# Hot-node attention weights: the source factor moves from scaled message rows into the weights, built by ScalarE in a PSUM bank, with matching changes to semaphores, aliases and buffers

A Trainium2 kernel in raw Bass, reviewed for correctness before it was run.

## The reference

~~~python
import numpy as np
import jax
import jax.numpy as jnp
def _softmax(x, axis=-1):
    return jax.nn.softmax(x, axis=axis)
def _gelu(x):
    return jax.nn.gelu(x, approximate=True)
def _silu(x):
    return jax.nn.silu(x)
def _sigmoid(x):
    return jax.nn.sigmoid(x)
def _layernorm(x, axis=-1, eps=1e-05):
    m = jnp.mean(x, axis=axis, keepdims=True)
    v = jnp.var(x, axis=axis, keepdims=True)
    return (x - m) / jnp.sqrt(v + eps)
def _scatter_add(tgt, idx, src, axis=0):
    return tgt.at[idx].add(src)
def _segment_sum(src, seg, n):
    return jax.ops.segment_sum(src, seg, n)
kernel_name = 'mk_gnn_resnorm_d1_gnn_r8_da2d11'
def setup_inputs(seed: int=0):
    np.random.seed(seed)
    _w = jnp.asarray
    def _rec_inputs():
        import jax
        import jax.numpy as jnp
        _gk = jax.random.key(seed)
        x = -0.000202 + 1 * jax.random.normal(jax.random.fold_in(_gk, 1), (6250, 128), jnp.float32)
        src = jax.random.randint(jax.random.fold_in(_gk, 2), (100000,), 0, 6250, jnp.int32)
        dst = jnp.minimum((6250 * jax.random.uniform(jax.random.fold_in(_gk, 3), (100000,)) ** 2.0).astype(jnp.int32), 49999)
        _o = jnp.argsort(dst, stable=True)
        src = src[_o]
        dst = dst[_o]
        return (x, src, dst)
    x, src, dst = _rec_inputs()
    def _L0_gnn_setup():
        import jax, jax.numpy as jnp
        import numpy as np
        N_NODES, N_EDGES = (6250, 100000)
        NODE_D, MSG_D, OUT_D = (128, 128, 128)
        def _linear_params(key, d_in, d_out):
            kw, _ = jax.random.split(key)
            W = jax.random.normal(kw, (d_in, d_out), jnp.float32) * np.float32(1.0 / np.sqrt(d_in))
            b = jnp.zeros((d_out,), jnp.float32)
            return (W, b)
        key = jax.random.key(seed)
        ks = jax.random.split(key, 12)
        node_features = jax.random.normal(ks[0], (N_NODES, NODE_D), jnp.float32)
        src = jax.random.randint(ks[1], (N_EDGES,), 0, N_NODES, dtype=jnp.int32)
        dst = jax.random.randint(ks[2], (N_EDGES,), 0, N_NODES, dtype=jnp.int32)
        W_msg_1, b_msg_1 = _linear_params(ks[3], NODE_D, MSG_D)
        W_msg_2, b_msg_2 = _linear_params(ks[4], MSG_D, MSG_D)
        W_msg_3, b_msg_3 = _linear_params(ks[5], MSG_D, MSG_D)
        W_att_1, b_att_1 = _linear_params(ks[6], 2 * NODE_D, 1)
        W_att_2, b_att_2 = _linear_params(ks[7], 2 * NODE_D, 1)
        W_att_3, b_att_3 = _linear_params(ks[8], 2 * NODE_D, 1)
        W_c1, b_c1 = _linear_params(ks[9], MSG_D + NODE_D, OUT_D)
        W_c2, b_c2 = _linear_params(ks[10], OUT_D, OUT_D)
        return {'node_features': node_features, 'src': src, 'dst': dst, 'W_msg_1': W_msg_1, 'b_msg_1': b_msg_1, 'W_msg_2': W_msg_2, 'b_msg_2': b_msg_2, 'W_msg_3': W_msg_3, 'b_msg_3': b_msg_3, 'W_att_1': W_att_1, 'b_att_1': b_att_1, 'W_att_2': W_att_2, 'b_att_2': b_att_2, 'W_att_3': W_att_3, 'b_att_3': b_att_3, 'W_c1': W_c1, 'b_c1': b_c1, 'W_c2': W_c2, 'b_c2': b_c2}
    _L0_gnn_all = _L0_gnn_setup()
    _L0_gnn_in = {k: v for k, v in _L0_gnn_all.items() if k in ('W_msg_1', 'b_msg_1', 'W_msg_2', 'b_msg_2', 'W_msg_3', 'b_msg_3', 'W_att_1', 'b_att_1', 'W_att_2', 'b_att_2', 'W_att_3', 'b_att_3', 'W_c1', 'b_c1', 'W_c2', 'b_c2')}
    del _L0_gnn_all
    return {'x': x, 'src': src, 'dst': dst, 'L0_gnn_W_msg_1': _L0_gnn_in['W_msg_1'], 'L0_gnn_b_msg_1': _L0_gnn_in['b_msg_1'], 'L0_gnn_W_msg_2': _L0_gnn_in['W_msg_2'], 'L0_gnn_b_msg_2': _L0_gnn_in['b_msg_2'], 'L0_gnn_W_msg_3': _L0_gnn_in['W_msg_3'], 'L0_gnn_b_msg_3': _L0_gnn_in['b_msg_3'], 'L0_gnn_W_att_1': _L0_gnn_in['W_att_1'], 'L0_gnn_b_att_1': _L0_gnn_in['b_att_1'], 'L0_gnn_W_att_2': _L0_gnn_in['W_att_2'], 'L0_gnn_b_att_2': _L0_gnn_in['b_att_2'], 'L0_gnn_W_att_3': _L0_gnn_in['W_att_3'], 'L0_gnn_b_att_3': _L0_gnn_in['b_att_3'], 'L0_gnn_W_c1': _L0_gnn_in['W_c1'], 'L0_gnn_b_c1': _L0_gnn_in['b_c1'], 'L0_gnn_W_c2': _L0_gnn_in['W_c2'], 'L0_gnn_b_c2': _L0_gnn_in['b_c2']}
def reference(x, src, dst, L0_gnn_W_msg_1, L0_gnn_b_msg_1, L0_gnn_W_msg_2, L0_gnn_b_msg_2, L0_gnn_W_msg_3, L0_gnn_b_msg_3, L0_gnn_W_att_1, L0_gnn_b_att_1, L0_gnn_W_att_2, L0_gnn_b_att_2, L0_gnn_W_att_3, L0_gnn_b_att_3, L0_gnn_W_c1, L0_gnn_b_c1, L0_gnn_W_c2, L0_gnn_b_c2):
    import jax
    import jax.numpy as jnp
    def _L0_gnn_ref(node_features, src, dst, W_msg_1, b_msg_1, W_msg_2, b_msg_2, W_msg_3, b_msg_3, W_att_1, b_att_1, W_att_2, b_att_2, W_att_3, b_att_3, W_c1, b_c1, W_c2, b_c2):
        import jax, jax.numpy as jnp
        import numpy as np
        N_NODES, N_EDGES = (6250, 100000)
        NODE_D, MSG_D, OUT_D = (128, 128, 128)
        def _linear_params(key, d_in, d_out):
            kw, _ = jax.random.split(key)
            W = jax.random.normal(kw, (d_in, d_out), jnp.float32) * np.float32(1.0 / np.sqrt(d_in))
            b = jnp.zeros((d_out,), jnp.float32)
            return (W, b)
        h = node_features
        N = h.shape[0]
        hs = h[src]
        hd = h[dst]
        e = jnp.concatenate([hs, hd], axis=1)
        a1 = jnp.exp(jax.nn.relu(e @ W_att_1 + b_att_1))
        a2 = jnp.exp(jax.nn.relu(e @ W_att_2 + b_att_2))
        a3 = jnp.exp(jax.nn.relu(e @ W_att_3 + b_att_3))
        att1 = jax.ops.segment_sum(a1, dst, num_segments=N)
        att2 = jax.ops.segment_sum(a2, dst, num_segments=N)
        att3 = jax.ops.segment_sum(a3, dst, num_segments=N)
        avg_a = (a1 / att1[dst] + a2 / att2[dst] + a3 / att3[dst]) / 3.0
        m = avg_a * jax.nn.relu(jax.nn.relu(jax.nn.relu(hs @ W_msg_1 + b_msg_1) @ W_msg_2 + b_msg_2) @ W_msg_3 + b_msg_3)
        deg = jax.ops.segment_sum(jnp.ones((src.shape[0], 1), h.dtype), dst, num_segments=N)
        h_neigh = jax.ops.segment_sum(m, dst, num_segments=N) / jnp.maximum(deg, 1.0)
        hc = jnp.concatenate([h, h_neigh], axis=1)
        out = jax.nn.relu(hc @ W_c1 + b_c1) @ W_c2 + b_c2
        return out
    x = _layernorm(x + _L0_gnn_ref(x, src, dst, L0_gnn_W_msg_1, L0_gnn_b_msg_1, L0_gnn_W_msg_2, L0_gnn_b_msg_2, L0_gnn_W_msg_3, L0_gnn_b_msg_3, L0_gnn_W_att_1, L0_gnn_b_att_1, L0_gnn_W_att_2, L0_gnn_b_att_2, L0_gnn_W_att_3, L0_gnn_b_att_3, L0_gnn_W_c1, L0_gnn_b_c1, L0_gnn_W_c2, L0_gnn_b_c2), axis=-1)
    return x
_drawn_inputs = setup_inputs
def setup_inputs(seed=0):
    import zlib
    import numpy as np
    out = dict(_drawn_inputs(seed))
    spreads = {'L0_gnn_b_msg_1': (0.0, 0.8),
     'L0_gnn_b_msg_2': (0.0, 2.0),
     'L0_gnn_b_msg_3': (0.0, 2.0),
     'L0_gnn_b_c1': (0.0, 0.395),
     'L0_gnn_b_c2': (0.0, 0.305)}
    factors = {'L0_gnn_W_msg_1': 8.0,
     'L0_gnn_W_msg_2': 7.931,
     'L0_gnn_W_msg_3': 4.98,
     'L0_gnn_W_att_1': 8.0,
     'L0_gnn_W_att_2': 8.0,
     'L0_gnn_W_att_3': 8.0}
    for name, (base, spread) in spreads.items():
        noise = np.random.default_rng([zlib.crc32(name.encode()), seed]).standard_normal(out[name].shape)
        drawn = base * np.exp(spread * noise) if base else spread * noise
        out[name] = jnp.asarray(drawn.astype(out[name].dtype))
    for name, factor in factors.items():
        out[name] = (out[name] * factor).astype(out[name].dtype)
    return out
~~~

## The kernel before

This version passed the check below.

Parts that the change does not touch are left out, as marked.

~~~python
import itertools
import math
import numpy as np
import concourse.bass as bass
import concourse.mybir as mybir
from contextlib import ExitStack
P = 128
HEADS = 3
WIN = 48
TILES = 2
GROUP = TILES * P
ROW = P + HEADS
CHUNK = 4
COLS = CHUNK * P
UNIT = 8
DONE = float(1 << 20)
FAR = 64.0
BEYOND = 4096.0
PARTS = 3 * HEADS
CELL = 32
SUMS_AT = 64
FLT_MAX = 3.4028234663852886e38
EPS = 1e-5
DOWN = 2.0 ** 64
REACH = 40.0
HOT = 3
HOT_GROUPS = 94
HOT_WIDTHS = (6, 9, 10)
PAIRS = 4
RING = 12
TWO, THREE = 2, 3
AHEAD = 3
NEAR = 6
Q_RING = 5
REGS = 16
EARLY = 10
EARLY_FROM, EARLY_EVERY = 3, 2
# ... lines 38 to 54 left out
def gnn_program(nc, x, x_t, src, dst, w_first, w_rest, b_rows, table, hot_table, near_table, q_table, early_table, ok_table, out,
                n_edges):
    f32, bf16, i32 = mybir.dt.float32, mybir.dt.bfloat16, mybir.dt.int32
    ALU, ACT, AX = mybir.AluOpType, mybir.ActivationFunctionType, mybir.AxisListType.X
# ... lines 59 to 81 left out
    COUNT_STEPS = -(-n_hot // PAIRS)
    HOT_AT = COUNT_STEPS + 2
    LONG = COUNT_STEPS
# ... lines 85 to 98 left out
    def nodes_of(c):
        return min(COLS, n_nodes - c * COLS)
    def block_nodes(i):
        return min(P, n_nodes - i * P)
    def tile_edges(g, h):
        return min(P, n_edges - g * GROUP - h * P)
    ctx = ExitStack()
    with ctx:
        def sb(name, shape, dt=f32):
            return ctx.enter_context(nc.sbuf_tensor(name, shape, dt))
        def sem(name):
            return ctx.enter_context(nc.semaphore(name))
# ... lines 111 to 139 left out
        hot_cols = max(HOT_WIDTHS) * n_blocks
        columns_i = counts_flat[:, :].bitcast(i32)[:, 0:hot_cols]
        LOGITS = 2 * HEADS
        per_node = sb("per_node", [P, n_blocks, LOGITS])
        powers = sb("powers", [P, n_blocks, LOGITS])
        ok_part = sb("ok_part", [P, 1])
        ok_col = sb("ok_col", [P, 1])
        wide_first = sb("wide_first", [P, n_rows])
        per_node_flat = per_node[:, :, :].rearrange("p b j -> p (b j)")
        inverse = per_node_flat[:, 0:n_blocks * HEADS].rearrange("p (b k) -> p b k", k=HEADS)
        ok_all = per_node_flat[:, n_blocks * HEADS:n_blocks * HEADS + P]
        assert n_blocks * HEADS + P <= n_blocks * LOGITS
        parts = sb("parts", [P, n_blocks + 1, PARTS], bf16)
        within = parts[:, :, :].rearrange("p b q -> p (b q)")[:, 0:n_blocks * LOGITS].rearrange(
            "p (b j) -> p b j", j=LOGITS)
        assert n_blocks * LOGITS <= (n_blocks + 1) * PARTS
        zero_col = sb("zero_col", [P, 1])
        one_col = sb("one_col", [P, 1])
        eps_col = sb("eps_col", [P, 1])
        down_col = sb("down_col", [P, 1])
        refine = sb("refine", [P, CHUNK])
        less_col = sb("less_col", [P, 1])
        less_col_i = sb("less_col_i", [P, 1], i32)
        n_hot_w = HEADS * hot_nodes
        FIN = max(6 * COLS, THREE * n_hot_w)
        fin = sb("fin", [P, FIN])
        x_fin = fin[:, 0:2 * COLS].rearrange("p (j i f) -> p j i f", j=2, f=P)
        y_fin = fin[:, 2 * COLS:4 * COLS].rearrange("p (j i f) -> p j i f", j=2, f=P)
# ... lines 168 to 177 left out
        HOT_RING = PAIRS * TILES
# ... lines 179 to 191 left out
        at_index += max(HOT_WIDTHS)
        same = fin[:, at_index:at_index + GROUP // 2].bitcast(bf16)
        at_index += GROUP // 2
        first_w = fin[:, at_index:at_index + P + 2]
        w1, b1, b2 = first_w[:, 0:P], first_w[:, P:P + 1], first_w[:, P + 1:P + 2]
        assert at_index + P + 2 <= FIN and 2 * n_ids <= at_index
        w2 = logits_or_x[:, n_ids:n_ids + P]
        assert n_ids + P <= HEADS * hot_nodes
        hot_wt = fin[:, 0:THREE * n_hot_w].rearrange("p (j k d) -> p j k d", j=THREE, k=HEADS)
        shared = sb("shared", [P, TWO * HEADS * (P + 1)])
        hot_scaled = shared[:, :].rearrange("p (j k f) -> p j k f", j=TWO, k=HEADS)
        n_out = HOT * HEADS * (P + 1)
        assert n_out <= FIN - 2 * 2 * COLS
        hot_out = fin[:, FIN - n_out:FIN].rearrange("p (h k f) -> p h k f", h=HOT, k=HEADS)
        ids_i = fin[:, 0:n_ids].bitcast(i32).rearrange("p (r e) -> p r e", e=GROUP)
        dist_near = fin[:, 0:n_ids // 2].bitcast(bf16).rearrange("p (r e) -> p r e", e=GROUP)
        dist = fin[:, n_ids:2 * n_ids].rearrange("p (r e) -> p r e", e=GROUP)
        assert n_ids // 2 <= n_lo and 2 * n_ids <= n_lo + n_comb
        dst_left = sb("dst_left", [P, n_rows, GROUP])
        src_t = sb("src_t", [P, TILES, n_groups], i32)
# ... lines 212 to 218 left out
        WORK = 9632
# ... lines 220 to 232 left out
        bank = [ctx.enter_context(nc.psum_tensor(f"bank{i}", [P, 512], f32)) for i in range(8)]
# ... lines 234 to 236 left out
        T_RING = 5
# ... lines 238 to 247 left out
        ACT_WORDS, POOL_FIRST = 1000, 2000
# ... lines 249 to 282 left out
        SPLIT_STEPS = 5
# ... lines 284 to 296 left out
        DIST_STEPS = 4
        ROW_STEPS = 3
# ... lines 299 to 321 left out
        with Straight(nc) as block:
            @block.sync
            def _(sp):
# ... lines 325 to 338 left out
                STORE_AT = {0: [0], 1: [1], 3: [2], 4: [3], 5: [4], 7: [5], 8: [6], 10: [7], n_chunks - 1: [8, 9]}
# ... lines 340 to 363 left out
            def _(act):
# ... lines 365 to 370 left out
                for s in range(n_chunks + 3):
                    if s < n_chunks:
# ... lines 373 to 381 left out
                        act.activation(h1[:, c % 2, 0:n], bank[L1_BANKS[c % 2]][:, 0:n], ACT.Relu,
                                       bias=b1[:, 0:1]).then_inc(s_h1, 1)
                    if 0 <= s - 3 < n_chunks:
                        d = s - 3
                        nb, m = blocks_of(d), min(nodes_of(d), P)
                        act.wait_ge(s_msg, d + 1)
                        act.activation(rows[0:m, d % THREE, 0:nb, 0:P], rows[0:m, d % THREE, 0:nb, 0:P],
                                       ACT.Relu).then_inc(s_row, 1)
                for a, b in late_pieces:
                    act.copy(acc_flat[:, a:b], zero_col[:, 0:1].to_broadcast([P, b - a])).then_inc(s_zero, 1)
            @block.vector
            def _(dve):
                chain = chained(dve, s_cdve)
                dve.wait_ge(s_const, 5)
                chain(dve.tensor_copy(less_col[:, :], less_col_i[:, :]))
                chain(dve.tensor_copy(columns[:, :], columns_i[:, 0:n_columns]))
                dve.tensor_copy(iota16[:, :], columns_i[:, :]).then_inc(s_counts, 1)
                dve.memset(parts[:, n_blocks, :], 0.0)
                dve.memset(one_col[:, :], 1.0)
                dve.memset(eps_col[:, :], EPS / DOWN)
                dve.memset(down_col[:, :], -0.5 * math.log(DOWN))
                for g in range(0, n_rows * P, CELL):
                    of = slice(g % P, g % P + CELL), slice(g // P, g // P + 1)
                    colder = max(g, min(n_hot, g + CELL - 1))
                    dve.memset(wide[of], float(width_of(min(colder, n_groups - 1))))
                    dve.memset(cap[of], float(n_nodes))
                chain(dve.memset(per_node[:, :, :], 0.0))
                for g in range(0, n_hot, CELL):
                    of = slice(g, min(g + CELL, n_hot)), slice(0, 1)
# ... lines 411 to 420 left out
                for s in range(n_chunks + 2):
                    if s < n_chunks:
# ... lines 423 to 428 left out
                        dve.tensor_scalar(h2[:, c % 2, 0:n], bank[L2_BANKS[c % 2]][:, 0:n], b2[:, 0:1], 0.0,
                                          ALU.add, ALU.max).then_inc(s_h2, 1)
                    if s == 0:
                        dve.wait_ge(s_wu, 32)
# ... lines 433 to 436 left out
                    if 0 <= s - 1 < n_chunks:
# ... lines 438 to 445 left out
                        dve.tensor_tensor(per_node[0:m, mine, :], logits,
                                          b_logit[0:m, :].unsqueeze(1).to_broadcast([m, nb, LOGITS]),
                                          ALU.add).then_inc(s_pq, 1)
                        dve.tensor_tensor(rows[0:m, d % THREE, 0:nb, 0:P],
                                          bank[L3_BANK + d % 2][0:m, 0:nb * P].rearrange(
                                              "p (i f) -> p i f", f=P),
                                          b3_all[0:m, :].unsqueeze(1).to_broadcast([m, nb, P]),
                                          ALU.add).then_inc(s_msg, 1)
                    for d in splits_at(s):
                        dve.wait_ge(s_pq, d + 1)
# ... lines 456 to 537 left out
        BLOCKS = 4
        hot_block, at = area(at, BLOCKS, 1 + ROW)
        assert at <= WORK
        Q_BANKS, SUM_BANKS, EXP_BANK, SIDE_BANKS = (1, 3), (0, 2), 4, (5, 6, 7)
        assert HOT * P <= HEADS * P and (HEADS + 1) * P <= 512
        assert columns_most + UNIT * PARTS <= 512
        LEFT_STEPS, LEFT_PE, LEFT_END = (0, 15, 16, 17), 18, 19
        assert LEFT_END < HOT_AT - 4 and LEFT_PE * PAIRS < n_hot
        ONES_AT = max(LEFT_END, early_units[-1])
        assert ONES_AT < HOT_AT - 2
        COUNT_BANKS = SIDE_BANKS + (EXP_BANK,)
        FOUR = len(COUNT_BANKS)
        LEFT_FREE = (LEFT_PE + 1) * PAIRS - FOUR + 1
        LEFT_NEXT = (LEFT_PE + 1) * PAIRS
        LEFT_BANK = COUNT_BANKS[LEFT_NEXT % FOUR]
        hot_end = HOT_AT + n_blocks + 2
        HOT_ADDED = 3
        BOUND_AT, POWER_AT, OK_AT = 1, 2, 10
        BOUND_STEPS, OK_STEPS = 3, 5
        assert OK_AT < LEFT_STEPS[1] and OK_AT < HOT_AT // 2
        INDEX_STEPS = 5 + len(range(0, n_hot, CELL))
        edges = [0, CELL, SUMS_AT, n_hot]
        assert HOT_WIDTHS[0] <= HOT_WIDTHS[1] <= HOT_WIDTHS[2] and SUMS_AT == 2 * CELL
        tally_parts = [(slice(0, n_hot), d) for d in range(HOT_WIDTHS[0])]
        tally_parts += [(slice(a, b), d) for j, (a, b) in enumerate(zip(edges, edges[1:]))
                        for d in range(HOT_WIDTHS[0], HOT_WIDTHS[j])]
        assert LEFT_STEPS[0] + len(tally_parts) < LEFT_STEPS[1]
        sizes = [CHUNK] * (n_blocks // CHUNK - 1)
# ... lines 566 to 568 left out
        FINAL_EVERY, FINAL_STEPS = (4, 3), 8
        LAST, LAST_FROM = len(finals) - 1, 2
        A, B, C = LAST - 3, LAST - 2, LAST - 1
# ... lines 572 to 576 left out
        U = len(first_order)
# ... lines 578 to 591 left out
        LATE_AT = U - 20
# ... lines 593 to 696 left out
        ADDED = HEADS - 1
# ... lines 698 to 707 left out
                pieces.append((ring[:, c % 2, at:at + whole, :],
                               of[b * P:(b + whole) * P, :].rearrange("(i p) f -> p i f", p=P)))
            if whole < nb:
                left = n_nodes - (b + whole) * P
                pieces.append((ring[0:left, c % 2, at + whole, :], of[(b + whole) * P:n_nodes, :]))
            return pieces
        x_late = shared[:, 0:sum(nb for _, nb in finals[B:]) * P].rearrange("p (i f) -> p i f", f=P)
        late_at = [sum(finals[d][1] for d in range(B, c)) for c in range(B, LAST + 1)]
        n_late = sum(finals[c][1] for c in range(B, LAST + 1))
        assert n_late * P <= TWO * HEADS * (P + 1)
        def x_of(c):
            nb = finals[c][1]
            if c >= B:
                return x_late[:, late_at[c - B]:late_at[c - B] + nb, :]
            return x_fin[:, c % 2, first_slot(c):first_slot(c) + nb, :]
        def late_bias(dve):
            dve.wait_ge(s_wu, 32)
            dve.wait_ge(s_xl, 32)
            here = x_late[:, 0:n_late, :]
            dve.tensor_tensor(here, here, bc2_all[:, :].unsqueeze(1).to_broadcast([P, n_late, P]),
                              ALU.add).then_inc(s_fxl, 1)
        def pieces_to(c):
            return sum(len(rows_of_final(d, x_fin, x)) for d in range(c + 1) if line(d) == line(c))
        def final_pe(pe, c, step, summed):
            b, nb = finals[c]
            at = first_slot(c)
            FIRST_BANK, SECOND_BANK, THIRD_BANK = final_banks(c)
            if step == 0:
                if c == 0:
                    pe.wait_ge(s_wu, 32)
                if summed is not None:
                    if c == 0:
                        pe.wait_ge(s_ha, 2 * HOT)
                    pe.wait_ge(s_acc, summed)
                if 1 <= c < LAST:
# ... lines 743 to 778 left out
        FINAL_Y, FINAL_FIT = 3, 5
        def final_act(act, c, step):
            nb, two, at = finals[c][1], c % 2, first_slot(c)
            mine = slice(at, at + nb)
            FIRST_BANK, SECOND_BANK, THIRD_BANK = final_banks(c)
# ... lines 784 to 815 left out
        def final_dve(dve, c, step):
            nb, two, at = finals[c][1], c % 2, first_slot(c)
            mine = slice(at, at + nb)
            FIRST_BANK, SECOND_BANK, THIRD_BANK = final_banks(c)
# ... lines 820 to 924 left out
        def edge_pass(first):
# ... lines 926 to 999 left out
            def one_hot_ready(eng, i):
                if by_dve(i):
                    eng.wait_ge(s_eq, made_by(i + 1, True))
                else:
                    eng.wait_ge(s_hot, made_by(i + 1, False))
            def window_registers(eng, end=n_groups, most=lambda g: n_nodes, from_row=win_row):
                regs = {}
# ... lines 1007 to 1015 left out
            with Straight(nc) if first else nc.Block() as block:
# ... lines 1017 to 1037 left out
                def _(sp):
# ... lines 1039 to 1045 left out
                    window = window_registers(sp, most=lambda g: P * (n_blocks + 1) - 1, from_row=q_row)
                    def load_q(i):
                        if i >= Q_RING:
                            sp.wait_ge(s_q, i - Q_RING + 1)
                        for j, g in enumerate(order[i]):
                            sp.dma_start(q_eye[:, slot(i, j), 0:PARTS],
                                         q_table[bass.ds(window(g), WIN, step=n_blocks + 1), :]).then_inc(s_qw[i % Q_RING], 16)
                    def load_block(b):
                        if b >= BLOCKS:
                            sp.wait_ge(s_hr, HEADS * (b - BLOCKS + 1))
                        m = block_nodes(b)
                        if b == 0:
                            sp.wait_ge(s_ones, 1)
                            for j in range(THREE):
                                sp.wait_ge(s_tab[j], 16 * len(range(j, n_chunks, THREE)))
                        sp.dma_start(hot_block[0:m, b % BLOCKS, 1:1 + ROW],
                                     table[b * P:b * P + m, :]).then_inc(s_hb[b % BLOCKS], 16)
                    def load_early(k):
                        if k == 0:
                            for j in range(THREE):
                                sp.wait_ge(s_kept[j], 16 * len(range(j, EARLY, THREE)))
                        else:
                            sp.wait_ge(s_e3, k)
                        sp.dma_start(early_h, early_table[k * P:(k + 1) * P, :]).then_inc(s_ein, 16)
                    load, load_late, load_behind, store, stored = final_sp(sp)
# ... lines 1071 to 1085 left out
                    HOT_STORES = HOT_AT // 2
                    loaded = full
                    for at in range(-AHEAD, n_steps):
# ... lines 1089 to 1095 left out
                        if first and at == POWER_AT:
                            sp.wait_ge(s_bound, BOUND_STEPS)
                            sp.dma_start(column(ok_table[:]), ok_part[:, :]).then_inc(s_okw, 16)
                        if first and at == POWER_AT + 2:
                            sp.wait_ge(s_okw, 16)
                            sp.dma_start(ok_all, ok_table[:].partition_broadcast(P)).then_inc(s_okr, 16)
                        if first and HOT_STORES <= at < HOT_STORES + HEADS:
                            k = at - HOT_STORES
                            if k == 0:
                                sp.wait_ge(s_power, 1)
                            for h in range(HOT):
                                to = (k * HOT + h) * P
                                sp.dma_start(column(hot_table[to:to + P]),
                                             powers[:, h, HEADS + k:HEADS + k + 1]).then_inc(s_hl, 16)
                        if first and at == HOT_AT - 4:
                            sp.wait_ge(s_hl, 16 * HEADS * HOT)
                            sp.wait_ge(s_left, len(LEFT_STEPS) + 2)
                            sp.wait_ge(s_e2, EARLY)
                            sp.dma_start(hot_b[:, :, :].rearrange("p k d -> p (k d)"),
                                         hot_table[:].partition_broadcast(P)).then_inc(s_hl, 16)
                        if first and 0 <= at - HOT_AT + 2 < n_blocks:
                            load_block(at - HOT_AT + 2)
                        if first and at == hot_end:
                            sp.wait_ge(s_hm, n_blocks)
                            for c in range(2):
                                load(c)
# ... lines 1122 to 1132 left out
                def _(pe):
# ... lines 1134 to 1178 left out
                    def third_early(k):
                        pe.wait_ge(s_eh2, k + 1)
                        for t in range(CHUNK):
                            last = pe.matmul(bank[EARLY_BANK][:, t * P:(t + 1) * P], early_h[:, t * P:(t + 1) * P],
                                             w3[:, :], start=True, stop=True)
                        last.then_inc(s_e3, 1)
                    def add_edges(i):
                        sums, rows_here, w = bank[SUM_BANKS[i % TWO]], rows_of(i), width(i)
# ... lines 1187 to 1205 left out
                    def count_edges(step):
                        for g in range(step * PAIRS, min((step + 1) * PAIRS, n_hot)):
                            n = width_of(g) * n_blocks
                            pe.wait_ge(s_lo, g // TWO + 1)
                            if g >= FOUR:
                                pe.wait_ge(s_cadd, g - FOUR + 1)
                            if g == LEFT_NEXT:
                                pe.wait_ge(s_left, len(LEFT_STEPS) + 1)
# ... lines 1214 to 1217 left out
                                          hot_comb[:, t % HOT_RING, 0:n], start=h == 0,
                                          stop=h == TILES - 1).then_inc(s_ct, 1)
                    def hot_edges(b):
                        m = block_nodes(b)
                        if b == 0:
                            pe.wait_ge(s_cadd, n_hot)
                            for h in range(HOT):
                                pe.matmul(bank[SIDE_BANKS[h]][:, 0:HEADS * (P + 1)], zero_col[:, 0:1].to_broadcast([P, P]),
                                          zero_col[:, 0:1].to_broadcast([P, HEADS * (P + 1)]), start=True, stop=False)
                        pe.wait_ge(s_hr, HEADS * (b + 1))
                        for k in range(HEADS):
                            pe.wait_ge(s_hw, HEADS * b + k + 1)
                            for h in range(HOT):
                                last = pe.matmul(bank[SIDE_BANKS[h]][:, k * (P + 1):(k + 1) * (P + 1)],
                                                 hot_wt[0:m, b % THREE, k, h * P:(h + 1) * P],
                                                 hot_scaled[0:m, b % TWO, k, :],
                                                 start=False, stop=b == n_blocks - 1 and k == HEADS - 1)
                        last.then_inc(s_hm, 1)
                    def turn_hot():
                        pe.wait_ge(s_hd, 2)
                        for h in range(HOT):
                            pe.wait_ge(s_hc, h + 1)
                            to = bank[SIDE_BANKS[h]]
                            for k in range(HEADS):
                                pe.transpose(to[:, k * P:(k + 1) * P], hot_out[:, h, k, 1:1 + P], ident[:, :])
                            sums = to[SUMS_AT:SUMS_AT + HEADS + 1, HEADS * P:(HEADS + 1) * P]
# ... lines 1244 to 1252 left out
                    for i in range(n_steps):
# ... lines 1254 to 1268 left out
                        if i == LEFT_PE:
                            pe.wait_ge(s_left, len(LEFT_STEPS))
                            if first:
                                pe.wait_ge(s_cadd, LEFT_FREE)
                            pe.transpose(bank[LEFT_BANK][0:1, 0:P], least[:, :], ident[:, :]).then_inc(s_least, 1)
                        if first and 0 <= i - HOT_AT - 2 < n_blocks:
                            hot_edges(i - HOT_AT - 2)
                        if first and i == hot_end:
                            turn_hot()
                        for c, step in final_steps(i):
                            final_pe(pe, c, step, groups_to(ready[c]))
                @block.scalar
                def _(act):
                    def bounded_powers():
                        act.wait_ge(s_bound, BOUND_STEPS)
                        act.activation(powers[:, :, :], powers[:, :, :], ACT.Exp).then_inc(s_power, 1)
                    def scale_rows(b):
                        m = block_nodes(b)
                        if b == 0:
                            act.wait_ge(s_ok, OK_STEPS)
                            act.wait_ge(s_e3, EARLY)
                        act.wait_ge(s_hb[b % BLOCKS], 16 * (b // BLOCKS + 1))
                        if b >= TWO:
                            act.wait_ge(s_hm, b - TWO + 1)
                        for k in range(HEADS):
                            act.activation(hot_scaled[0:m, b % TWO, k, :], hot_block[0:m, b % BLOCKS, 0:1 + P], ACT.Copy,
                                           scale=powers[0:m, b, k:k + 1]).then_inc(s_hr, 1)
                    def one_hot(i):
                        if by_dve(i):
                            return
                        before, n = made_by(i, False), len(order[i]) * GROUP
                        near_landed(act, i)
                        for h in range(-(-n // COLS)):
                            here = near_of(i)[:, h * COLS:min((h + 1) * COLS, n)]
                            act.activation(here, here, ACT.Abs, bias=less_col[0:WIN, 0:1]).then_inc(s_gap, 1)
                            act.wait_ge(s_gap, before + h + 1)
                            act.activation(here, here, ACT.Relu, bias=one_col[0:WIN, 0:1],
                                           scale=-1.0).then_inc(s_hot, 1)
                    def exps(i):
                        n = n_tiles(i) * HEADS
# ... lines 1309 to 1312 left out
                    def low_hots(step):
# ... lines 1314 to 1316 left out
                        for a in range(step * PAIRS, min((step + 1) * PAIRS, n_hot), TWO):
# ... lines 1318 to 1320 left out
                            for g in groups:
                                for h in range(TILES):
                                    t = g * TILES + h
                                    act.activation(hot_lo[:, t % HOT_RING, :], iota16[:, 0:P], ACT.Abs,
                                                   bias=lo_t[:, g, h:h + 1], scale=-1.0).then_inc(s_lod, 1)
                            at, n = a * TILES % HOT_RING, len(groups) * TILES
                            act.wait_ge(s_lod, (groups[-1] + 1) * TILES)
                            here = hot_lo[:, at:at + n, :]
                            act.activation(here, here, ACT.Relu, bias=one_col[:, 0:1], scale=-1.0).then_inc(s_lo, 1)
                    def tally(n):
                        cell, d = tally_parts[n]
# ... lines 1332 to 1336 left out
                        act.activation(same[cell, :], hit[cell, 0, :], ACT.Abs, bias=columns[cell, d:d + 1],
                                       scale=-1.0).then_inc(s_tally, 1)
                        act.wait_ge(s_tally, 2 * n + 1)
                        act.activation(same[cell, :], same[cell, :], ACT.Relu, bias=one_col[cell, 0:1], scale=-1.0,
# ... lines 1341 to 1351 left out
                    def hidden_early(k, layer):
                        ready, bias, made = ((s_e1, b1, s_eh1), (s_e2, b2, s_eh2))[layer]
                        act.wait_ge(ready, k + 1)
                        act.activation(early_h, bank[EARLY_BANK][:, 0:COLS], ACT.Relu, bias=bias).then_inc(made, 1)
                    def relu_early(k):
                        act.wait_ge(s_erow, k + 1)
                        act.activation(early_rows(k), early_rows(k), ACT.Relu).then_inc(s_emsg, 1)
                    for i in range(AHEAD):
                        one_hot(i)
                    mask_copy(0)
                    exps(0)
                    if first:
                        act.wait_ge(s_counts, 1)
                        act.wait_ge(s_cdve, 2)
                        words = counts_flat[:, :].bitcast(f32)
                        for a, b in count_pieces:
                            act.copy(words[:, a:b], zero_col[:, 0:1].to_broadcast([P, b - a])).then_inc(s_zero, 1)
                    for i in range(n_steps):
                        if i + 1 < n_units:
                            mask_copy(i + 1)
                            exps(i + 1)
                        k = early_turn(i)
                        if k is not None and i % EARLY_EVERY == 1 and k < EARLY:
                            hidden_early(k, 0)
                        if first and i < COUNT_STEPS:
                            low_hots(i)
                        if k is not None and i % EARLY_EVERY == 0:
                            if k >= 1:
# ... lines 1380 to 1384 left out
                        for c, step in final_steps(i):
                            final_act(act, c, step)
                        if i + AHEAD < n_units:
                            one_hot(i + AHEAD)
                        if first and 0 <= i - LEFT_STEPS[0] - 1 < len(tally_parts):
                            tally(i - LEFT_STEPS[0] - 1)
                        if first and i == POWER_AT:
                            bounded_powers()
                        if first and 0 <= i - HOT_AT - 1 < n_blocks:
                            scale_rows(i - HOT_AT - 1)
                @block.vector
                def _(dve):
                    chain = chained(dve, s_prep)
                    if not first:
                        dve.memset(cap[:, :], float(n_nodes)).then_inc(s_capped, 1)
                        dve.wait_ge(s_capped, 1)
                        for step in range(DIST_STEPS):
                            node_distances(dve, chain, step, cap[:, :])
                    dve.wait_ge(s_ptr, 1)
# ... lines 1404 to 1421 left out
                    if first:
# ... lines 1423 to 1427 left out
                        dve.wait_ge(s_src, 32)
                        dve.wait_ge(s_kept[0], 16 * len(range(0, EARLY, THREE)))
                        index(dve.tensor_scalar(low, of_src, P - 1, None, ALU.bitwise_and))
                        index(dve.tensor_scalar(high, of_src, 7, None, ALU.logical_shift_right))
# ... lines 1432 to 1448 left out
                    def add_counts(g):
# ... lines 1450 to 1454 left out
                        if g >= 1:
                            dve.wait_ge(s_cadd, g)
                        here = counts[:, :, bass.ds(start, w)]
                        dve.tensor_tensor(here, here, bank[COUNT_BANKS[g % FOUR]][:, 0:w * n_blocks].rearrange(
                            "p (b d) -> p b d", d=w), ALU.add).then_inc(s_cadd, 1)
                    def count_step(i):
                        for j in range(PAIRS):
# ... lines 1462 to 1470 left out
                                          win_col[0:n_hot, 0:1], None, ALU.is_equal).then_inc(s_hd, 1)
                    def tally_done():
                        dve.wait_ge(s_hd, 1)
                        dve.wait_ge(s_tally, 2 * len(tally_parts))
                        dve.wait_ge(s_ok, OK_STEPS)
                        dve.tensor_scalar(tally_rows[0:n_hot, :, HEADS], tally_sum[0:n_hot, :], ok_col[0:n_hot, 0:1], None,
                                          ALU.mult).then_inc(s_hd, 1)
                    def hot_weights(b, k):
                        m = block_nodes(b)
                        if b == 0 and k == 0:
                            dve.wait_ge(s_hl, 16 * (HEADS * HOT + 1))
                            dve.wait_ge(s_cadd, n_hot)
                            dve.wait_ge(s_ok, OK_STEPS)
                        if b >= THREE:
                            dve.wait_ge(s_hm, b - THREE + 1)
                        dve.scalar_tensor_tensor(hot_wt[0:m, b % THREE, k, :], hot_b[0:m, k, :], inverse[0:m, b, k:k + 1],
                                                 counts[0:m, b, :], ALU.max, ALU.mult).then_inc(s_hw, 1)
                    def bound():
                        bounded = chained(dve, s_bound)
                        dve.wait_ge(s_qt, 32)
                        bounded(dve.tensor_scalar(powers[:, :, :], per_node[:, :, :], -REACH, REACH, ALU.max, ALU.min))
                        bounded(dve.tensor_tensor(within, per_node[:, :, :], powers[:, :, :], ALU.is_equal))
                        bounded(dve.tensor_reduce(ok_part[:, :], within.rearrange("p b j -> p (b j)"), AX, ALU.min))
                    def use_powers():
                        known = chained(dve, s_ok)
                        dve.wait_ge(s_okr, 16)
                        dve.wait_ge(s_power, 1)
                        known(dve.tensor_reduce(ok_col[:, :], ok_all, AX, ALU.min))
                        known(dve.reciprocal(inverse, powers[:, :, 0:HEADS]))
                        known(dve.tensor_scalar(powers[:, :, 0:HEADS], powers[:, :, 0:HEADS], ok_col[:, 0:1], None,
                                                ALU.mult))
                        known(dve.tensor_copy(wide_first[:, :], wide[:, :]))
                        known(dve.tensor_scalar(wide_first[0:n_hot, 0:1], wide[0:n_hot, 0:1], ok_col[0:n_hot, 0:1], None,
                                                ALU.mult))
                    def copy_hot():
                        dve.wait_ge(s_hm, n_blocks)
                        for h in range(HOT):
                            dve.tensor_copy(hot_out[:, h, :, :], bank[SIDE_BANKS[h]][:, 0:HEADS * (P + 1)].rearrange(
                                "p (k f) -> p k f", k=HEADS)).then_inc(s_hc, 1)
                    def add_hot(done):
                        dve.wait_ge(s_acc, done)
                        for h in range(HOT):
# ... lines 1513 to 1515 left out
                            dve.tensor_tensor(acc[:, 0:HEADS, nodes], acc[:, 0:HEADS, nodes],
                                              of[:, 0:HEADS * P].rearrange("p (k d) -> p k d", k=HEADS),
                                              ALU.add).then_inc(s_ha, 1)
                            dve.tensor_tensor(sums_all[:, nodes], sums_all[:, nodes],
                                              of[SUMS_AT:SUMS_AT + HEADS + 1, HEADS * P:(HEADS + 1) * P],
                                              ALU.add).then_inc(s_ha, 1)
                        dve.wait_ge(s_ha, 2 * HOT)
                    def one_hot(i):
                        n = len(order[i]) * GROUP
# ... lines 1525 to 1548 left out
                    def another_pass():
# ... lines 1550 to 1553 left out
                        if first:
                            dve.scalar_tensor_tensor(more[:, :], least_all[:, :], DONE, late[:, :],
                                                     ALU.is_lt, ALU.max).then_inc(s_left, 1)
                        else:
                            dve.tensor_scalar(more[:, :], least_all[:, :], DONE, None, ALU.is_lt).then_inc(s_left, 1)
                    window = window_registers(dve)
                    def logits_of(i):
# ... lines 1561 to 1563 left out
                        dve.tensor_reduce(mine, from_q(i)[:, :, 0:PARTS].rearrange("p t (j k) -> p t k j", j=3),
                                          AX, ALU.add).then_inc(s_qs, 1)
                        rows_landed(dve, i)
                        dve.wait_ge(s_qs, i + 1)
                        if early(i) is not None:
                            n = CHUNK
                        dve.tensor_tensor(mine[:, 0:n, :], mine[:, 0:n, :], rows_of(i)[:, 0:n, P:ROW],
                                          ALU.add).then_inc(s_lg, 1)
                    def rows_early(k):
                        dve.wait_ge(s_e3, k + 1)
                        before = max((n for n in range(n_units) if place[n] <= place[early_units[k]] + 1 - RING),
                                     default=-1)
# ... lines 1576 to 1702 left out
_INS = ["x", "src", "dst",
# ... lines 1704 to 1729 left out
def kernel(**inputs):
# ... lines 1731 to 1734 left out
    for name, v in laid_out({name: np.asarray(inputs[name]) for name in _INS}).items():
        arrays[f"in_{name}"] = np.ascontiguousarray(v)
        a[name] = nc.dram_tensor(f"in_{name}", v.shape, mybir.dt.from_np(v.dtype), kind="ExternalInput").ap()
    n, d = inputs["x"].shape
    table = nc.dram_tensor("message_table", (n, ROW), mybir.dt.float32, kind="Internal").ap()
    hot_table = nc.dram_tensor("hot_logits", (HEADS * HOT * P,), mybir.dt.float32, kind="Internal").ap()
    n_near = -(-inputs["src"].shape[0] // (GROUP * P)) * GROUP * P
    near_table = nc.dram_tensor("near_nodes", (n_near,), mybir.dt.bfloat16, kind="Internal").ap()
    q_table = nc.dram_tensor("logit_parts", ((P + WIN) * (-(-n // P) + 1), PARTS), mybir.dt.bfloat16, kind="Internal").ap()
    early_table = nc.dram_tensor("early_rows", (EARLY * P, COLS), mybir.dt.float32, kind="Internal").ap()
    ok_table = nc.dram_tensor("within_reach", (P,), mybir.dt.float32, kind="Internal").ap()
    out = nc.dram_tensor("out", (n, d), mybir.dt.float32, kind="ExternalOutput").ap()
# ... lines 1747 to 1751 left out
~~~

## The change

For the hot destination nodes, the old code scaled each block's message rows by the source power and took the maximum of the destination power and the inverse source power. The new code has ScalarE compute `relu(p*h - 1)` into PSUM, and VectorE adds `ok_col` and multiplies by the edge counts. Since `relu(p*h - 1) + 1` equals `max(p*h, 1)`, TensorE can use the loaded `hot_block` rows unscaled. The reciprocal, the `inverse` alias and the `hot_scaled` ring go away, and `shared` shrinks.

~~~diff
--- before.py
+++ after.py
@@ -145,17 +145,17 @@
         ok_part = sb("ok_part", [P, 1])
         ok_col = sb("ok_col", [P, 1])
         wide_first = sb("wide_first", [P, n_rows])
         per_node_flat = per_node[:, :, :].rearrange("p b j -> p (b j)")
-        inverse = per_node_flat[:, 0:n_blocks * HEADS].rearrange("p (b k) -> p b k", k=HEADS)
-        ok_all = per_node_flat[:, n_blocks * HEADS:n_blocks * HEADS + P]
-        assert n_blocks * HEADS + P <= n_blocks * LOGITS
+        ok_all = per_node_flat[:, 0:P]
+        assert P <= n_blocks * LOGITS
         parts = sb("parts", [P, n_blocks + 1, PARTS], bf16)
         within = parts[:, :, :].rearrange("p b q -> p (b q)")[:, 0:n_blocks * LOGITS].rearrange(
             "p (b j) -> p b j", j=LOGITS)
         assert n_blocks * LOGITS <= (n_blocks + 1) * PARTS
         zero_col = sb("zero_col", [P, 1])
         one_col = sb("one_col", [P, 1])
+        less_one = sb("less_one", [P, 1])
         eps_col = sb("eps_col", [P, 1])
         down_col = sb("down_col", [P, 1])
         refine = sb("refine", [P, CHUNK])
         less_col = sb("less_col", [P, 1])
@@ -197,10 +197,10 @@
         assert at_index + P + 2 <= FIN and 2 * n_ids <= at_index
         w2 = logits_or_x[:, n_ids:n_ids + P]
         assert n_ids + P <= HEADS * hot_nodes
         hot_wt = fin[:, 0:THREE * n_hot_w].rearrange("p (j k d) -> p j k d", j=THREE, k=HEADS)
-        shared = sb("shared", [P, TWO * HEADS * (P + 1)])
-        hot_scaled = shared[:, :].rearrange("p (j k f) -> p j k f", j=TWO, k=HEADS)
+        SHARED = 5 * P
+        shared = sb("shared", [P, SHARED])
         n_out = HOT * HEADS * (P + 1)
         assert n_out <= FIN - 2 * 2 * COLS
         hot_out = fin[:, FIN - n_out:FIN].rearrange("p (h k f) -> p h k f", h=HOT, k=HEADS)
         ids_i = fin[:, 0:n_ids].bitcast(i32).rearrange("p (r e) -> p r e", e=GROUP)
@@ -397,8 +397,9 @@
                 chain(dve.tensor_copy(columns[:, :], columns_i[:, 0:n_columns]))
                 dve.tensor_copy(iota16[:, :], columns_i[:, :]).then_inc(s_counts, 1)
                 dve.memset(parts[:, n_blocks, :], 0.0)
                 dve.memset(one_col[:, :], 1.0)
+                dve.memset(less_one[:, :], -1.0)
                 dve.memset(eps_col[:, :], EPS / DOWN)
                 dve.memset(down_col[:, :], -0.5 * math.log(DOWN))
                 for g in range(0, n_rows * P, CELL):
                     of = slice(g % P, g % P + CELL), slice(g // P, g // P + 1)
@@ -552,9 +553,9 @@
         LEFT_BANK = COUNT_BANKS[LEFT_NEXT % FOUR]
         hot_end = HOT_AT + n_blocks + 2
         HOT_ADDED = 3
         BOUND_AT, POWER_AT, OK_AT = 1, 2, 10
-        BOUND_STEPS, OK_STEPS = 3, 5
+        BOUND_STEPS, OK_STEPS = 3, 4
         assert OK_AT < LEFT_STEPS[1] and OK_AT < HOT_AT // 2
         INDEX_STEPS = 5 + len(range(0, n_hot, CELL))
         edges = [0, CELL, SUMS_AT, n_hot]
         assert HOT_WIDTHS[0] <= HOT_WIDTHS[1] <= HOT_WIDTHS[2] and SUMS_AT == 2 * CELL
@@ -713,9 +714,9 @@
             return pieces
         x_late = shared[:, 0:sum(nb for _, nb in finals[B:]) * P].rearrange("p (i f) -> p i f", f=P)
         late_at = [sum(finals[d][1] for d in range(B, c)) for c in range(B, LAST + 1)]
         n_late = sum(finals[c][1] for c in range(B, LAST + 1))
-        assert n_late * P <= TWO * HEADS * (P + 1)
+        assert n_late * P <= SHARED and COLS <= SHARED
         def x_of(c):
             nb = finals[c][1]
             if c >= B:
                 return x_late[:, late_at[c - B]:late_at[c - B] + nb, :]
@@ -1051,9 +1052,9 @@
                             sp.dma_start(q_eye[:, slot(i, j), 0:PARTS],
                                          q_table[bass.ds(window(g), WIN, step=n_blocks + 1), :]).then_inc(s_qw[i % Q_RING], 16)
                     def load_block(b):
                         if b >= BLOCKS:
-                            sp.wait_ge(s_hr, HEADS * (b - BLOCKS + 1))
+                            sp.wait_ge(s_hm, b - BLOCKS + 1)
                         m = block_nodes(b)
                         if b == 0:
                             sp.wait_ge(s_ones, 1)
                             for j in range(THREE):
@@ -1223,16 +1224,16 @@
                             pe.wait_ge(s_cadd, n_hot)
                             for h in range(HOT):
                                 pe.matmul(bank[SIDE_BANKS[h]][:, 0:HEADS * (P + 1)], zero_col[:, 0:1].to_broadcast([P, P]),
                                           zero_col[:, 0:1].to_broadcast([P, HEADS * (P + 1)]), start=True, stop=False)
-                        pe.wait_ge(s_hr, HEADS * (b + 1))
+                        rows_here = hot_block[0:m, b % BLOCKS, 0:1 + P]
+                        pe.wait_ge(s_hb[b % BLOCKS], 16 * (b // BLOCKS + 1))
                         for k in range(HEADS):
                             pe.wait_ge(s_hw, HEADS * b + k + 1)
                             for h in range(HOT):
                                 last = pe.matmul(bank[SIDE_BANKS[h]][:, k * (P + 1):(k + 1) * (P + 1)],
                                                  hot_wt[0:m, b % THREE, k, h * P:(h + 1) * P],
-                                                 hot_scaled[0:m, b % TWO, k, :],
-                                                 start=False, stop=b == n_blocks - 1 and k == HEADS - 1)
+                                                 rows_here, start=False, stop=b == n_blocks - 1 and k == HEADS - 1)
                         last.then_inc(s_hm, 1)
                     def turn_hot():
                         pe.wait_ge(s_hd, 2)
                         for h in range(HOT):
@@ -1281,19 +1282,18 @@
                 def _(act):
                     def bounded_powers():
                         act.wait_ge(s_bound, BOUND_STEPS)
                         act.activation(powers[:, :, :], powers[:, :, :], ACT.Exp).then_inc(s_power, 1)
-                    def scale_rows(b):
-                        m = block_nodes(b)
-                        if b == 0:
+                    def hot_excess(b, k):
+                        m, n = block_nodes(b), HEADS * b + k
+                        if n == 0:
+                            act.wait_ge(s_hl, 16 * (HEADS * HOT + 1))
+                            act.wait_ge(s_cadd, n_hot)
                             act.wait_ge(s_ok, OK_STEPS)
-                            act.wait_ge(s_e3, EARLY)
-                        act.wait_ge(s_hb[b % BLOCKS], 16 * (b // BLOCKS + 1))
-                        if b >= TWO:
-                            act.wait_ge(s_hm, b - TWO + 1)
-                        for k in range(HEADS):
-                            act.activation(hot_scaled[0:m, b % TWO, k, :], hot_block[0:m, b % BLOCKS, 0:1 + P], ACT.Copy,
-                                           scale=powers[0:m, b, k:k + 1]).then_inc(s_hr, 1)
+                        else:
+                            act.wait_ge(s_hw, n)
+                        act.activation(bank[EXP_BANK][0:m, 0:hot_nodes], hot_b[0:m, k, :], ACT.Relu, bias=less_one[0:m, 0:1],
+                                       scale=powers[0:m, b, k:k + 1]).then_inc(s_hr, 1)
                     def one_hot(i):
                         if by_dve(i):
                             return
                         before, n = made_by(i, False), len(order[i]) * GROUP
@@ -1366,8 +1366,10 @@
                         words = counts_flat[:, :].bitcast(f32)
                         for a, b in count_pieces:
                             act.copy(words[:, a:b], zero_col[:, 0:1].to_broadcast([P, b - a])).then_inc(s_zero, 1)
                     for i in range(n_steps):
+                        if first and 0 <= i - HOT_AT - 1 < n_blocks:
+                            hot_excess(i - HOT_AT - 1, 1)
                         if i + 1 < n_units:
                             mask_copy(i + 1)
                             exps(i + 1)
                         k = early_turn(i)
@@ -1390,9 +1392,11 @@
                             tally(i - LEFT_STEPS[0] - 1)
                         if first and i == POWER_AT:
                             bounded_powers()
                         if first and 0 <= i - HOT_AT - 1 < n_blocks:
-                            scale_rows(i - HOT_AT - 1)
+                            hot_excess(i - HOT_AT - 1, 2)
+                        if first and 0 <= i - HOT_AT < n_blocks:
+                            hot_excess(i - HOT_AT, 0)
                 @block.vector
                 def _(dve):
                     chain = chained(dve, s_prep)
                     if not first:
@@ -1476,16 +1480,13 @@
                         dve.tensor_scalar(tally_rows[0:n_hot, :, HEADS], tally_sum[0:n_hot, :], ok_col[0:n_hot, 0:1], None,
                                           ALU.mult).then_inc(s_hd, 1)
                     def hot_weights(b, k):
                         m = block_nodes(b)
-                        if b == 0 and k == 0:
-                            dve.wait_ge(s_hl, 16 * (HEADS * HOT + 1))
-                            dve.wait_ge(s_cadd, n_hot)
-                            dve.wait_ge(s_ok, OK_STEPS)
+                        dve.wait_ge(s_hr, HEADS * b + k + 1)
                         if b >= THREE:
                             dve.wait_ge(s_hm, b - THREE + 1)
-                        dve.scalar_tensor_tensor(hot_wt[0:m, b % THREE, k, :], hot_b[0:m, k, :], inverse[0:m, b, k:k + 1],
-                                                 counts[0:m, b, :], ALU.max, ALU.mult).then_inc(s_hw, 1)
+                        dve.scalar_tensor_tensor(hot_wt[0:m, b % THREE, k, :], bank[EXP_BANK][0:m, 0:hot_nodes], ok_col[0:m, 0:1],
+                                                 counts[0:m, b, :], ALU.add, ALU.mult).then_inc(s_hw, 1)
                     def bound():
                         bounded = chained(dve, s_bound)
                         dve.wait_ge(s_qt, 32)
                         bounded(dve.tensor_scalar(powers[:, :, :], per_node[:, :, :], -REACH, REACH, ALU.max, ALU.min))
@@ -1495,9 +1496,8 @@
                         known = chained(dve, s_ok)
                         dve.wait_ge(s_okr, 16)
                         dve.wait_ge(s_power, 1)
                         known(dve.tensor_reduce(ok_col[:, :], ok_all, AX, ALU.min))
-                        known(dve.reciprocal(inverse, powers[:, :, 0:HEADS]))
                         known(dve.tensor_scalar(powers[:, :, 0:HEADS], powers[:, :, 0:HEADS], ok_col[:, 0:1], None,
                                                 ALU.mult))
                         known(dve.tensor_copy(wide_first[:, :], wide[:, :]))
                         known(dve.tensor_scalar(wide_first[0:n_hot, 0:1], wide[0:n_hot, 0:1], ok_col[0:n_hot, 0:1], None,
~~~

## The check

The check is the build for the chip, then a run in the instruction-level simulator with its race detector on. The run must end, and the outputs must be finite and agree with the reference within bounds. The ways it can end:

A. it passes
B. a data race: two accesses to the same memory (SBUF, PSUM or DRAM) that nothing orders, a PSUM bank conflict among them
C. a semaphore race: a wait that different increments can meet, or an increment or clear that is not ordered with a wait and can change what the wait sees
D. deadlock or hang: instructions wait on each other for ever, whether the build finds the cycle, the simulator stops, or the run times out
E. NaN or inf turns up in an output or on the way
F. wrong values: finite, but they differ from the reference by more than the check allows
G. a read of memory that was never written or still holds another tile's data, or an access out of bounds
H. the build refuses the kernel: no space, an operand or instruction that the hardware rules do not allow, or a check of the builder such as low-precision accumulation
I. the chip stops the program with an error

## The review, before the run

**Algebra.** The old product was `p * max(h, 1/p) * count * row`; the new one is `(relu(p*h - 1) + 1) * count * row`. `powers[:, :, 0:HEADS]` is already multiplied by `ok_col`. With ok = 0 the excess is relu(-1) = 0 and the sum with `ok_col` is 0, so the hot path still vanishes. Column 0 of `rows_here` is the ones column, so the attention sums keep their meaning. REACH = 40 bounds `p*h` by e^80, about 5.5e34. These inputs give logit halves with a standard deviation near 5.7, so products stay far below overflow.

**Bank 4 (`EXP_BANK`).**
- It was the fourth count bank. The first `hot_excess` waits `act.wait_ge(s_cadd, n_hot)`, so all count matmuls and their reads are finished.
- After that, ScalarE write n waits `s_hw >= n` and VectorE read n waits `s_hr >= HEADS*b + k + 1`. This is a strict one-slot handshake.
- The width is 384 fp32, or 1536 bytes, inside one 2 KiB bank. Only one operand of the `scalar_tensor_tensor` is in PSUM, as the Trainium skill's PSUM page requires.
- `LEFT_NEXT` = 76, so `LEFT_BANK` is bank 5, not 4. The hot sums use banks 5 to 7. The first final waits `s_ha`, which comes after every hot weight.

**Sequence of `hot_excess`.** (0,0) runs at the end of step HOT_AT. Each later step runs (b,1) at its start, then (b,2) and (b+1,0) at its end. That is exactly n = 0 to 146, in order and without gaps.

**Moved waits.** VectorE no longer waits on `s_hl`, `s_cadd` and `s_ok` itself. It waits `s_hr >= 1`, which ScalarE raises only after all three, so the order holds transitively. `OK_STEPS` = 4 matches the four remaining `known(...)` calls.

**`hot_block`.** TensorE is now the reader. It waits `s_hb[b % BLOCKS]`, and SP reuses a slot after `s_hm >= b - BLOCKS + 1`, which follows that slot's last matmul. The ones column is ordered by `s_ones`, then SP, then the DMA, then `s_hb`. SP at step HOT_AT-2+b now waits for TensorE's work of the same step number, one step later than before. The loop starts at `-AHEAD`, so the loads that TensorE step needs appear to be issued already.

**`hot_b`.** ScalarE now reads it. Every later overwrite after `s_hm >= n_blocks` follows all `s_hw`, hence all `s_hr`.

**`shared`.** The dropped `s_e3` wait protected `early_h` from `hot_scaled`, which no longer exists. For `n_late`, 49 blocks minus 11 chunks of 4 leaves 5. The old assert allowed at most 6, so the last three finals hold at most 5 blocks and fit 640 columns.

**`ok_all`.** It moves to columns 0:128 of `per_node`. The DMA into it follows `s_okw`, hence `s_bound >= 3`, hence the last visible reads of `per_node`. The old place overlaid later blocks under the same order.

**`less_one`.** It is set without its own increment, just like `one_col`. ScalarE reads it after `s_ok`, which comes from far later VectorE instructions on the same queue.

**Least trusted place.** This is the interleaving of ScalarE and VectorE with a single PSUM slot. `hot_excess(b, 1)` stands ahead of `mask_copy(i+1)` and `exps(i+1)`, and it blocks until VectorE has done `hot_weights(b, 0)`. If VectorE first needed ScalarE's work of that same step, the two would wait for ever.

The call sites of `hot_weights` are not shown. `exps(0)` runs before the loop and step i makes `exps(i+1)`. The placement (1 at the start, 2 and the next 0 at the end) fits heads spread over the VectorE step.

Chances: A 71%, B 7%, C 2%, D 13%, E 1%, F 3%, G 1%, H 2%, I 0%.

Forecast: A

## The result

The version read memory that it had not written, or went out of bounds.

~~~text
RuntimeError: Attempt to read data for sbuf tensor shared (id: 36) accessed memory that's partially uninitialized
~~~

## The repair

A later version passed the same check. Against the failing version:

~~~diff
--- before.py
+++ after.py
@@ -393,18 +393,19 @@
             def _(dve):
                 chain = chained(dve, s_cdve)
                 dve.wait_ge(s_const, 5)
                 chain(dve.tensor_copy(less_col[:, :], less_col_i[:, :]))
                 chain(dve.tensor_copy(columns[:, :], columns_i[:, 0:n_columns]))
                 dve.tensor_copy(iota16[:, :], columns_i[:, :]).then_inc(s_counts, 1)
                 dve.memset(parts[:, n_blocks, :], 0.0)
                 dve.memset(one_col[:, :], 1.0)
                 dve.memset(less_one[:, :], -1.0)
+                dve.memset(shared[:, COLS:SHARED], 0.0)
                 dve.memset(eps_col[:, :], EPS / DOWN)
                 dve.memset(down_col[:, :], -0.5 * math.log(DOWN))
                 for g in range(0, n_rows * P, CELL):
                     of = slice(g % P, g % P + CELL), slice(g // P, g // P + 1)
                     colder = max(g, min(n_hot, g + CELL - 1))
                     dve.memset(wide[of], float(width_of(min(colder, n_groups - 1))))
                     dve.memset(cap[of], float(n_nodes))
                 chain(dve.memset(per_node[:, :, :], 0.0))
                 for g in range(0, n_hot, CELL):
~~~

## Why

**What the change removed.** The old ring `hot_scaled` was a view of `shared`, with `TWO * HEADS * (P + 1)` = 774 columns. `scale_rows(b)` wrote `hot_scaled[0:m, b % TWO, k, :]`. Blocks 0 and 1 have m = 128, so between them they wrote all 774 columns on all 128 partitions. The change deletes that writer and shrinks `shared` to `SHARED = 5 * P` = 640 columns.

**Who still writes `shared`.**
- `early_h` appears to be its first `COLS` = 512 columns. Its definition is left out. The new `assert ... COLS <= SHARED`, the old `act.wait_ge(s_e3, EARLY)` in `scale_rows`, and the lower bound of the repair all point there. Its loads come from `early_table[k * P:(k + 1) * P, :]`, which is 128 rows by 512 columns.
- The late rows of x go into `x_late`, the first `n_late * P` columns.

In the code shown, columns 512 to 639 therefore depend on the x loads alone.

**The partial block.** There are 6250 nodes, which is 48 * 128 + 106, so block 48 has 106 rows. The row helper shown takes a partial block as `ring[0:left, c % 2, at + whole, :]`, with `left` = 106 here. The late loader itself is left out, but `dve.wait_ge(s_xl, 32)` fits two loads, one of whole blocks and one of the remainder. Partitions 106 to 127 of the last block's slot receive nothing.

**The read.** `late_bias` takes `here = x_late[:, 0:n_late, :]` on all 128 partitions and adds the bias in place. The new assert allows `n_late` at most 5. If it were 4 or less, no shown view would read past column 511, and a memset of the columns above could not have helped. So `n_late` is 5, and the last slot is columns 512 to 639. The cells on 22 partitions by 128 columns of that slot have no visible writer left. That is the message: "sbuf tensor shared (id: 36) accessed memory that's partially uninitialized". The rest of the slot is loaded, which explains "partially".

In the version before, those cells held leftover scaled message rows, so the same full-height read was allowed.

**The repair.** Its only line is `dve.memset(shared[:, COLS:SHARED], 0.0)`, in VectorE's first block. It writes columns 512 to 639 on every partition before any late load; the load then overwrites the 106 real rows and the others stay zero until `late_bias` adds the bias to them. This gives the padding a defined value, so it cures the read instead of hiding it. It leaves columns 0 to 511 alone, which fits those columns having `early_h` as their writer. The ScalarE weights, the new semaphore waits, `less_one` and the moved `ok_all` are unchanged in the passing version and have nothing to do with the fault.

**Not settled.** The message names the tensor, not the instruction. The call of `late_bias` and the other users of `x_of` are left out, so a different full-height reader could have been first. Limiting `late_bias` to the loaded rows might be another repair, if no later reader takes all partitions; not run.

## On a chip

For this add, probably harmless as far as can be seen: it would take whatever SBUF held in 22 padding rows that are no nodes, and the Trainium skill's page "VectorE: DVE Perf Modes" says each partition lane is independent, so this add cannot carry them into real rows. The version before passed the check with leftover data there. Whether a later matmul mixes those rows across partitions, where a NaN bit pattern could spread, is not shown.

## The review in hindsight

The step that went wrong is the paragraph on `shared`: "the last three finals hold at most 5 blocks and fit 640 columns." It found the right number of blocks and checked only that the view fits. It also said that `hot_scaled` "no longer exists" and took that as one hazard fewer, without asking which bytes that ring had been the only one to write.

Three visible places pointed to it, though the definition of `early_h` and the late loader are left out. `here = x_late[:, 0:n_late, :]` reads all partitions. `ring[0:left, c % 2, at + whole, :]` shows that a partial block fills only `left` rows, and 6250 - 48 * 128 gives 106. The deleted `scale_rows` wrote 774 columns on 128 partitions, while `early_h` is 512 columns wide, so the fifth late slot lost its only visible full-height writer.

The review gave G 1% and spent its doubt on the handshake over `EXP_BANK`. The passing version keeps that handshake unchanged, so its reading of that place as safe was right as far as the check shows.

## What to carry to other kernels

When a change deletes a writer of a buffer that other views share, list every remaining reader of those bytes and find a writer, ordered before the read, for each partition and column it touches. Start with the partial last block: a load of `0:left` rows followed by a VectorE read of all 128 partitions passes this simulator only if something wrote the padding before that read. Checking that the remaining views still fit says nothing about whether they are initialised.
